# A change to a kernel

A Trainium2 kernel in raw Bass. Each change is traced through the code before it is run; then its result is given, and at the end why.

## The inputs

From the reference program:

~~~python
kernel_name = 'mk_adj_resnorm_d2_adj_r2_29b0ca'
~~~

The reference program's inputs, by name, type and shape:

~~~text
x: float32 [4096, 128]
adj: float32 [4096, 4096]
L0_gnn_W: float32 [128, 128]
L0_gnn_a: float32 [4, 64]
L1_gnn_x2: float32 [4096, 128]
L1_gnn_eps1: float32 [1]
L1_gnn_eps2: float32 [1]
L1_gnn_W1: float32 [3, 128, 128]
L1_gnn_b1: float32 [3, 128]
L1_gnn_W2: float32 [3, 128, 128]
L1_gnn_b2: float32 [3, 128]
L1_gnn_Wm: float32 [128, 256]
L1_gnn_bm: float32 [128]
~~~

## The kernel

This version passes the check below. Parts that the changes do not touch are left out, as marked.

~~~python
from contextlib import ExitStack
import concourse.bass as bass
from concourse import mybir
F32 = mybir.dt.float32
F16 = mybir.dt.float16
F8 = mybir.dt.float8e4
U8 = mybir.dt.uint8
I32 = mybir.dt.int32
ALU = mybir.AluOpType
ACT = mybir.ActivationFunctionType
X = mybir.AxisListType.X
RMAX = bass.bass_isa.ReduceOp.max
P = 128
Q = 32
NB = P // Q
K = 4
MASK_BYTE = 56.0
MASK_ONE = 1.0
STEP_GAIN = 2.0 ** 90
HP_TOP = 2.0 ** 15
# ... lines 21 to 29 stand in the diff
    N, F = x.shape
    H, FH = a.shape[0], a.shape[1] // 2
    NT = N // P
    NC = NT // K
    CH = K * P
    JB = N // NB
    G = FH + 1
# ... lines 37 to 39 left out
    ACC = AX + F
    BANK0 = 3 * HB
    L = w1.shape[0]
    with ExitStack() as ctx:
        def sb(name, shape, dt):
            return ctx.enter_context(nc.sbuf_tensor(name, shape, dt))
        def sem(name):
            return ctx.enter_context(nc.semaphore(name))
        KEPT = 2
        s_dram = nc.dram_tensor("s_rows", [H, N], F32).ap()
# ... lines 50 to 52 left out
        parts = sb("parts", [P, NT, 2, 2 * H * G + F], F16)
        mask = sb("mask", [P, 2 * K, NB * JB], F8)
        maskT = sb("maskT", [P, 2, NC, CH], I32)
        ring = sb("ring", [P, RING, H, CH], I32)
        s_all = sb("s_all", [P, 2, H, CH], F32)
        sums = sb("sums", [P, K, ACC], F32)
        ident = sb("ident", [P, P], F32)
        wext = sb("wext", [P, F + 2 * H], F32)
        ds = sb("ds", [P, NT, 2 * H], F32)
        dneg = sb("dneg", [P, NT, H], F32)
        dbig = sb("dbig", [P, NT, H], F32)
        uw = sb("uw", [P, 2, NT, H], F32)
        top = sb("top", [P, H + 1], F32)
        topall = sb("topall", [P, H + 1], F32)
        top_xw = sb("top_xw", [P, NC], F32)
        hscale = sb("hscale", [P, 1], F32)
        rden = sb("rden", [P, K, H], F32)
        x2top = sb("x2top", [P, 5], F32)
# ... lines 71 to 75 left out
        stats = sb("stats", [P, NT, 6], F32)
        moments = sb("moments", [P, K, 2], F32)
        mean = sb("mean", [P, NT], F32)
        spread = sb("spread", [P, NT], F32)
        var = sb("var", [P, NT], F32)
# ... lines 81 to 99 stand in the diff
        vz = flat_sums[:, ACC * K - 2 * NT * H:ACC * K].rearrange("p (q t h) -> p q t h", q=2, h=H)
# ... lines 101 to 109 stand in the diff
            "p (r k f) -> p r k f", r=2, f=F)
        hid = s_all[:].rearrange("p r h i -> p (r h) i")
        res = flat_sums[:, 0:3 * K * F].rearrange("p (r k f) -> p r k f", r=3, f=F)
        ring8 = ring[:].rearrange("p r h i -> p (r h i)").bitcast(U8).rearrange(
            "p (r h i k) -> p r h i k", r=RING, h=H, k=K)
# ... lines 115 to 124 left out
        gin_masks = [maskTf8[:, r] for r in range(2)] + ringTf8
# ... lines 126 to 132 left out
        s_stored = sem("s_stored")
        xw_top = sem("xw_top")
        s_landed = [sem(f"s_landed{r}") for r in range(2)]
        mask_stored = [sem(f"mask_stored{r}") for r in range(2)]
        x2s_stored = sem("x2s_stored")
        x2s_landed = [sem(f"x2s_landed{r}") for r in range(2)]
        ring_landed = sem("ring_landed")
        mask_landed = [sem(f"mask_landed{r}") for r in range(2)]
        out_stored = sem("out_stored")
# ... lines 142 to 151 stand in the diff
        exp_ready = sem("exp_ready")
        vz_scaled = sem("vz_scaled")
        part_ready = sem("part_ready")
        den_cols = sem("den_cols")
        first_ready = sem("first_ready")
        second_ready = sem("second_ready")
        turned = sem("turned")
        act_steps = sem("act_steps")
        dve_steps = sem("dve_steps")
        b_ready = sem("b_ready")
        b_used = sem("b_used")
# ... lines 163 to 181 left out
        x2_topall = sem("x2_topall")
        x2_scale = sem("x2_scale")
        x2_first = sem("x2_first")
        x2_second = sem("x2_second")
# ... lines 186 to 194 left out
        def wait(eng, s, value):
            if not isinstance(value, int) or value > 0:
                eng.wait_ge(s, value)
        def wait_apart(eng, counts):
            for q, v in counts:
                wait(eng, q, v)
            eng.sem_inc(passed, 1)
        def attention_chunks(eng, chunk):
            chunk(0, 0)
            chunk(1, 1)
            with eng.Fori(0, (NC - 4) // 2) as i:
                chunk(i * 2 + 2, 0)
                chunk(i * 2 + 3, 1)
# ... lines 208 to 214 stand in the diff
            with eng.Fori(0, (NC - KEPT) // 2) as i:
                step(i * 2 + 2, i * 2, 0)
                step(i * 2 + 3, i * 2 + 1, 1)
# ... lines 218 to 221 left out
        def combine_sums(eng, n, tiles, settle):
            for t in tiles:
                last = eng.tensor_tensor(full[:, t, :, 0:4:2, :], full[:, t, :, 0:4:2, :],
# ... lines 225 to 229 left out
            for q in range(2):
                last = eng.tensor_tensor(
# ... lines 232 to 239 left out
        def attention_output(eng, n, tiles):
            t0, t1 = tiles[0], tiles[-1] + 1
            return eng.tensor_tensor(g_out[:, t0:t1], full[:, t0:t1, :, 0, 0:FH],
                                     rden[:, t0:t1].unsqueeze(3).to_broadcast([P, t1 - t0, H, FH]), ALU.mult)
        steps = [(k, h) for k in range(K) for h in range(H)]
# ... lines 245 to 264 stand in the diff
                sp.dma_start(s_all[:, par, :, :], s_v[n].partition_broadcast(P)).then_inc(s_landed[par], 16)
            def store_x2_sums(n):
                sp.wait_ge(dve_evac, n * K + K)
                sp.dma_start(x2s_dram[n].rearrange("p (k f) -> p k f", k=K),
                             sums[:, :, AX:ACC]).then_inc(x2s_stored, 16)
            def load_chunk(n, par):
                early, last = (isinstance(n, int) and n == m for m in (1, NC - 1))
                if not last:
                    sp.wait_ge(turned, n * K)
                    sp.dma_start(mask_dram[n - 1], mask_v[1 - par]).then_inc(mask_stored[1 - par], 16)
                if not early:
                    sp.wait_ge(act_steps, (n - 1) * NC)
# ... lines 277 to 283 stand in the diff
                sp.dma_start(wraw[:, l, :], w1[l]).then_inc(gin_w_landed, 16)
                sp.dma_start(wraw[:, L + l, :], w2[l]).then_inc(gin_w_landed, 16)
            sp.dma_start(wraw[:, 2 * L:2 * L + 2, :],
                         wm.rearrange("o (q i) -> o q i", q=2)).then_inc(gin_w_landed, 16)
            with nc.allow_non_contiguous_dma("a bias per partition"):
                sp.dma_start(bias[:, 0:L], b1.rearrange("l f -> f l")).then_inc(gin_w_landed, 16)
                sp.dma_start(bias[:, L:2 * L], b2.rearrange("l f -> f l")).then_inc(gin_w_landed, 16)
            sp.dma_start(bm_all[:], bm.partition_broadcast(P)).then_inc(gin_w_landed, 16)
# ... lines 292 to 298 stand in the diff
                load_chunk(i * 2 + 2, 0)
                load_chunk(i * 2 + 3, 1)
            load_chunk(NC - 2, 0)
            load_chunk(NC - 1, 1)
            sp.wait_ge(turned, NC * K)
# ... lines 304 to 315 left out
            sp.wait_ge(b_used, NC * NC)
# ... lines 317 to 326 left out
            sp.dma_start(mask_v[0], mask_dram[2]).then_inc(mask_landed[0], 16)
# ... lines 328 to 330 left out
            sp.dma_start(mask_v[1], mask_dram[3]).then_inc(mask_landed[1], 16)
            load_x2_sums(3, 1)
            store(2, 0)
            for p in (6, 7):
                sp.wait_ge(gin_done, p - 1)
                sp.dma_start(mask_v[p % 2], mask_dram[p - KEPT]).then_inc(mask_landed[p % 2], 16)
# ... lines 337 to 340 left out
            sp.wait_ge(out_stored, NC * 16 * NB)
        @block.gpsimd
        def _(pool):
            pool.memset(ident[:], 0.0).then_inc(ident_zero, 1)
# ... lines 345 to 347 left out
            def load_chunk(n):
                for t in range(K):
                    if n >= 2:
                        pool.wait_ge(turned, (n - 2) * K + t + 1)
                    for b in (0, 2, 1, 3):
                        pool.dma_start(mask[b * Q:(b + 1) * Q, n % 2 * K + t, :].rearrange(
# ... lines 354 to 368 stand in the diff
                def settle(ins):
                    ins.then_inc(g_chain, 1)
                    made[0] += 1
# ... lines 372 to 382 left out
                                          ALU.max, ALU.add))
                pool.tensor_tensor(rows_of(xs, n, tiles), rows_of(xs, n, tiles), g_out[:, t0:t1],
                                   ALU.add).then_inc(x_added, 1)
# ... lines 386 to 391 stand in the diff
            for n in range(NC):
                if n + 3 < NC:
                    load_chunk(n + 3)
                combine(n, tuple(range(K)) if n < NC - 1 else pool_tiles)
        @block.tensor
        def _(pe):
            pe.wait_ge(ident_ready, 1)
            pe.wait_ge(x_landed, 16 * NB)
# ... lines 400 to 449 stand in the diff
                            wait_apart(pe, [(act_evac, n * K + (t + 1 - K)),
                                            (dve_evac, n * K + (t + 1 - K))])
                        for k in range(K):
                            cols = slice(t * P, (t + 1) * P)
                            for h in range(H):
# ... lines 455 to 475 stand in the diff
                        pe.wait_ge(hid_ready, n * (2 * L + 2) + 2 * l + q + 1)
                        pe.matmul(ps[:, 4 + q, :], wt[:, q * L + l, :], hid[:, 2 * q + l % 2, :],
                                  start=True, stop=True).then_inc(mlp_done, 1)
                def merge():
                    pe.wait_ge(hid_ready, n * (2 * L + 2) + 2 * L + 2)
                    wait(pe, sum_ready, n)
                    for k in range(K):
                        for q in range(2):
                            mm = pe.matmul(ps[:, 6, k * F:(k + 1) * F],
                                           hid[:, 2 * q + L % 2, k * P:(k + 1) * P], wt[:, 2 * L + q, :],
                                           start=(k == 0 and q == 0), stop=(q == 1), skip_group_check=True)
                    mm.then_inc(merged, 1)
                return [lambda l=l: layer(l) for l in range(L)] + [merge]
# ... lines 489 to 494 left out
            def turn_x2_sums(p, par):
                pe.wait_ge(x2s_landed[par], p * 8 + (16 - 8 * par))
                for k in range(K):
                    mm = pe.transpose(ps[:, 2 * par + 1, k * P:(k + 1) * P], x2s[:, par, k, :], ident[:])
                mm.then_inc(gin_done, 1)
            def gather(p, par, masks, landed, work, every):
                wait_apart(pe, [landed,
                                (hid_ready, p * (2 * L + 2) + (2 - 2 * (2 * L + 2)))])
                for c in range(NC):
                    add_neighbours(c, par, masks)
                    if work and c % every == every - 1:
                        work.pop(0)()
                turn_x2_sums(p, par)
            for p in range(KEPT):
                wait_apart(pe, [(act_evac, NC * K - K + p + 1)])
                for c in range(NC - 1):
                    wait_apart(pe, [(y_second, c + 1)])
                    add_neighbours(c, p, gin_masks[p])
            wait_apart(pe, [(act_evac, NC * K), (dve_evac, NC * K)])
            for p in range(KEPT):
                wait_apart(pe, [(y_second, NC)])
                add_neighbours(NC - 1, p, gin_masks[p])
# ... lines 517 to 571 stand in the diff
            def evacuate(n):
                wait(act, combined, n)
                for t in range(K):
                    act.wait_ge(acc_done, n * K + (t + 1))
                    act.activation(sums[:, t, 0:BANK0], ps[:, 2 * t, 0:BANK0],
# ... lines 577 to 598 stand in the diff
                    elu_exponential(n - 1)
            attention_chunks(act, compare)
            def root(made):
                act.wait_ge(var_ready, made)
                t = (made - 1) * (NT - K)
                act.activation(std[:, t:t + (NT - K if made == 1 else K)],
                               var[:, t:t + (NT - K if made == 1 else K)], ACT.Sqrt).then_inc(std_ready, 1)
            def y_first_part(c):
                act.wait_ge(y_ready, c + 1)
                act.activation(ypart[:, c, 0], xs[:, c * K:(c + 1) * K, :], ACT.Copy,
                               scale=Y_GAIN).then_inc(y_first, 1)
# ... lines 610 to 617 left out
            def gin_layers(n, c, par):
                act.wait_ge(gin_done, n + 1)
                for q in range(2):
                    wait(act, merged, n)
                    act.activation(hid[:, 2 * q, :], ps[:, 2 * par + q, :], ACT.Copy,
                                   scale=gain[:, q:q + 1]).then_inc(hid_ready, 1)
                for l in range(L):
                    for q in range(2):
                        act.wait_ge(mlp_done, n * 2 * L + 2 * l + q + 1)
                        act.activation(hid[:, 2 * q + (l + 1) % 2, :], ps[:, 4 + q, :], ACT.Relu,
                                       bias=bias[:, q * L + l:q * L + l + 1]).then_inc(hid_ready, 1)
# ... lines 629 to 633 left out
        def _(dve):
            links = [0]
            def link(ins):
                links[0] += 1
                ins.then_inc(chain, 1)
                dve.wait_ge(chain, links[0])
            dve.wait_ge(w_landed, 32)
            wv = wext[:, 0:F].rearrange("p (h f) -> p h f", h=H)
            for q, at in ((1, F), (0, F + H)):
                link(dve.tensor_tensor(w_a, wv, a_all[:, :, q * FH:(q + 1) * FH], ALU.mult))
# ... lines 644 to 676 stand in the diff
                    maskT[:, par, :, t * P:(t + 1) * P].rearrange("p c (b i) -> p b c i", b=NB),
                    mask[:, par * K + t, :].bitcast(I32).rearrange("p (b c w) -> p b c w", b=NB, w=Q)
                ).then_inc(turned, 1)
            dve.wait_ge(topall_ready, 1)
            dall = topall[:, 0:H].unsqueeze(1).to_broadcast([P, NT, H])
            link(dve.tensor_tensor(ds[:, :, H:2 * H], ds[:, :, H:2 * H], dall, ALU.add))
            dve.tensor_tensor(ds[:, :, 0:H], ds[:, :, 0:H], dall, ALU.subtract).then_inc(exp_ready, 1)
            dve.tensor_scalar(uw[:, 0], ds[:, :, H:2 * H], 1.0 - SLOPE, 0.0, ALU.mult,
                              ALU.min).then_inc(exp_ready, 1)
            dve.tensor_scalar(uw[:, 1], ds[:, :, H:2 * H], 1.0 - SLOPE, 0.0, ALU.mult,
# ... lines 687 to 707 stand in the diff
                for t in range(K):
                    dve.wait_ge(acc_done, n * K + (t + 1))
                    dve.tensor_copy(sums[:, t, BANK0:ACC], ps[:, 2 * t + 1, 0:ACC - BANK0]).then_inc(dve_evac, 1)
            def reciprocals(n, tiles=tuple(range(K)), made=0):
                t0, t1 = tiles[0], tiles[-1] + 1
                dve.tensor_scalar(rden[:, t0:t1], full[:, t0:t1, :, 0, FH], hscale[:, 0:1], None,
                                  ALU.mult).then_inc(den_scaled, 1)
                dve.wait_ge(den_scaled, n + (1 + made))
                return dve.reciprocal(rden[:, t0:t1], rden[:, t0:t1])
            def row_statistics(n):
                for k in range(K):
                    last = dve.bn_stats(stats[:, bass.ds(n * K + k, 1), :].rearrange("p a s -> p (a s)"),
                                        xs[:, bass.ds(n * K + k, 1), :].rearrange("p a f -> p (a f)"))
                return last
            def mask_group(n, par, c):
                m = n * NC + c
                dve.wait_ge(act_steps, m + 1)
# ... lines 725 to 728 left out
            def compare(n, par):
                first, second, final = (isinstance(n, int) and n == m for m in (0, 1, NC - 1))
                for c in range(NC):
                    m = n * NC + c
                    if first and c == 2:
                        dve.wait_ge(x2_second, 1)
                    if c == (2 if second else 3) and not first:
                        evacuate(n - 1)
                    wait(dve, b_used, m + (1 - RING))
                    if c == 0:
                        dve.wait_ge(*s_there(n, par))
                        dve.wait_ge(turned, n * K + K)
                    if first and c == 0:
                        dve.sem_inc(dve_steps, 1)
                    else:
                        for k, h in steps[act_count(n, c):]:
                            last = dve.tensor_scalar(
                                ring8[:, c % RING, h, :, k], s_all[:, par, h, :],
                                dneg[:, c * K + k, h:h + 1], MASK_BYTE, ALU.is_gt, ALU.mult)
# ... lines 748 to 753 stand in the diff
                    if c == 6 and not first:
                        dve.wait_ge(den_ready, n)
                        reciprocals(n - 1).then_inc(rden_ready, 1)
                    if c >= NC - K and not final:
                        if c == NC - K:
                            wait(dve, acc_done, n * K)
                            wait(dve, mask_stored[1 - par], n * 8 + (0 if first else 8 * par))
                        turn(n + 1, 1 - par, c - (NC - K))
                mask_group(n, par, NC - 1)
# ... lines 763 to 769 stand in the diff
                dve.tensor_tensor(mm, stats[:, t0:t1, 1], stats[:, t0:t1, 4], ALU.add)
                dve.tensor_tensor(dd, stats[:, t0:t1, 1], stats[:, t0:t1, 4], ALU.subtract)
                link(dve.tensor_tensor(vv, stats[:, t0:t1, 2], stats[:, t0:t1, 5], ALU.add))
                dve.tensor_scalar(mm, mm, 0.5, None, ALU.mult)
# ... lines 774 to 777 left out
            def y_rows(c):
                for t in range(c * K, (c + 1) * K):
                    last = dve.tensor_scalar(xs[:, t, :], xs[:, t, :], mean[:, t:t + 1], rstd[:, t:t + 1],
                                             ALU.subtract, ALU.mult)
                last.then_inc(y_ready, 1)
            def y_rest(c):
                dve.wait_ge(y_first, c + 1)
                dve.scalar_tensor_tensor(out=ypart[:, c, 1], in0=xs[:, c * K:(c + 1) * K, :], scalar=Y_GAIN,
                                         in1=ypart[:, c, 0], op0=ALU.mult,
                                         op1=ALU.subtract).then_inc(y_second, 1)
            dve.wait_ge(stats_ready, NC - 1)
            row_moments(0, NT - K)
            dve.wait_ge(gin_w_landed, 16 * (2 * L + 6))
# ... lines 791 to 802 left out
            dve.wait_ge(uw_ready, 2)
# ... lines 804 to 829 left out
            def finish(n, c, par):
                cen, o = res[:, 0], res[:, 2]
                base = links[0]
                wait(dve, o_ready, n)
                dve.wait_ge(merged, n + 1)
                dve.tensor_tensor(cen, ps[:, 6, :].rearrange("p (k f) -> p k f", k=K),
                                  xs[:, bass.ds(c * K, K), :], ALU.add).then_inc(sum_ready, 1)
                dve.wait_ge(sum_ready, n + 1)
                for k in range(K):
                    last = dve.bn_stats(stats[:, k, :], cen[:, k, :])
                last.then_inc(chain, 1)
                wait_apart(dve, [(chain, n * 2 + (base + 1))])
                for k in range(K):
                    last = dve.bn_aggr(moments[:, k, :], stats[:, k, :])
                last.then_inc(o_var, 1)
                dve.wait_ge(o_std, n + 1)
                dve.reciprocal(rstd[:, 0:K], std[:, 0:K]).then_inc(chain, 1)
                dve.wait_ge(chain, n * 2 + (base + 2))
                wait(dve, out_stored, n * (16 * NB))
# ... lines 849 to 874 left out
~~~

## The check

Each version is built for the chip and then run in the instruction-level simulator with its race detector on. The run must end, and the outputs must be finite and agree with the reference within bounds. A version can fail by a data race, a semaphore race, a deadlock, NaN or inf, wrong values, a read of memory that it has not written, or a refusal by the build. The simulator fills memory that was never written with NaN and refuses most reads of bytes that still belong to an earlier tile.

## Change 1, to the kernel above

~~~diff
--- before.py
+++ after.py
@@ -21,9 +21,10 @@
 Y_GAIN = 2.0 ** 10
 RING = 4
 PARTS = 3
-ACT_STEPS = 10
-ACT_FIRST = 9
-EARLY = 2
+GROUP = 8
+ACT_STEPS = 9
+ACT_FIRST = 10
+X2_FROM = 2
 SLOPE = 0.2
 LN_EPS = 1e-5
 def gat_gin_resnorm_kernel(nc, x, adj, w, a, x2, eps1, eps2, w1, b1, w2, b2, wm, bm, out):
@@ -81,19 +82,21 @@
         std = sb("std", [P, NT], F32)
         ln_eps = sb("ln_eps", [P, 1], F32)
         rstd = sb("rstd", [P, NT], F32)
+        third_part = sb("third_part", [P, GROUP * H * G], F32)
         ps = ctx.enter_context(nc.psum_tensor("ps", [P, 8, 512], F32))
         flat_ring = ring[:].rearrange("p r h i -> p (r h i)").bitcast(F32)
-        vz_part = parts[:, :, :, 0:2 * H * G].rearrange("p t r (q h g) -> p t r q h g", q=2, h=H)
+        group_parts = parts[:, :, :, 0:2 * H * G].rearrange("p t r (q n) -> p t r q n", q=2)
         head_parts = parts[:, :, :, 0:2 * H * G].rearrange("p t r (q h g) -> p t h q r g", q=2, h=H)
         z_x2_part = parts[:, :, :, H * G:2 * H * G + F]
         x2part = parts[:, :, :, 2 * H * G:2 * H * G + F].rearrange("p t r f -> p r t f")
         flat_parts = parts[:].rearrange("p t r n -> p (t r n)").bitcast(F32)
-        xT = flat_parts[:, 0:N]
-        wraw = flat_parts[:, N:N + (2 * L + 2) * P].rearrange("p (l n) -> p l n", n=P)
+        xT = mask[:, K:2 * K, :].rearrange("p s j -> p (s j)").bitcast(F32)
+        late = 2 * GROUP * (2 * H * G + F)
+        s_rows = flat_parts[0:H, late:late + N]
+        wraw = flat_parts[:, late + N:late + N + (2 * L + 2) * P].rearrange("p (l n) -> p l n", n=P)
         x2raw = flat_ring[:, RING * H * CH - NT * F:].rearrange("p (t f) -> p t f", f=F)
         xw = maskT[:, 1].bitcast(F32).rearrange("p c i -> p (c i)").rearrange(
             "p (t f) -> p t f", f=F)
-        s_rows = s_all[:].rearrange("p r h i -> p (r h i)")[0:H, :]
         flat_sums = sums[:].rearrange("p t n -> p (t n)")
         w_a = flat_sums[:, 0:F].rearrange("p (h f) -> p h f", h=H)
         a_all = flat_sums[:, F:F + H * 2 * FH].rearrange("p (h f) -> p h f", h=H)
@@ -101,9 +104,10 @@
         vz_den = flat_sums[:, ACC * K - 4 * NT * H:ACC * K - 2 * NT * H].rearrange(
             "p (q t h) -> p q t h", q=2, h=H)
         own = F + H * 2 * FH
-        part = [place.rearrange("p (t g) -> p t g", g=G) for place in (
-            flat_sums[:, own:own + NT * G], flat_sums[:, own + NT * G:own + 2 * NT * G],
-            flat_ring[:, H * CH:H * CH + NT * G])]
+        part = [place.rearrange("p (n g) -> p n g", g=G) for place in (
+            flat_sums[:, own:own + GROUP * H * G], flat_sums[:, own + GROUP * H * G:own + 2 * GROUP * H * G],
+            third_part[:])]
+        w_src_all = flat_sums[:, own:own + H * P].rearrange("p (h n) -> p h n", h=H)
         ypart = mask[:, 0:K, :].rearrange("p s j -> p (s j)").bitcast(F16).rearrange(
             "p (c q k f) -> p c q k f", q=2, k=K, f=F)
         x2s = mask[:, K:2 * K, :].rearrange("p s j -> p (s j)").bitcast(F32)[:, 0:2 * K * F].rearrange(
@@ -142,10 +146,21 @@
         ident_zero = sem("ident_zero")
         ident_ready = sem("ident_ready")
         topall_ready = sem("topall_ready")
-        wext_ready = sem("wext_ready")
-        pe_pro = sem("pe_pro")
-        act_pro = sem("act_pro")
-        dve_pro = sem("dve_pro")
+        w_src_ready = sem("w_src_ready")
+        xt_turned = sem("xt_turned")
+        xt_even = sem("xt_even")
+        xt_odd = sem("xt_odd")
+        s_first_sums = sem("s_first_sums")
+        s_first = sem("s_first")
+        xw_sums = sem("xw_sums")
+        xw_ready = sem("xw_ready")
+        ds_ready = sem("ds_ready")
+        dbig_ready = sem("dbig_ready")
+        top_ready = sem("top_ready")
+        wt_turned = sem("wt_turned")
+        wt_ready = sem("wt_ready")
+        s_row_sums = sem("s_row_sums")
+        s_row_ready = sem("s_row_ready")
         chain = sem("chain")
         vz_ready = sem("vz_ready")
         uw_ready = sem("uw_ready")
@@ -208,7 +223,9 @@
             chunk(NC - 2, 0)
             chunk(NC - 1, 1)
         def s_there(n, par):
-            return s_landed[par], (n + (2 - par)) * 8
+            if isinstance(n, int) and n == 0:
+                return s_first, 1
+            return s_landed[par], (n + par) * 8
         def gin_chunks(eng, step):
             for p in range(KEPT):
                 step(p, NC - KEPT + p, p)
@@ -245,20 +262,16 @@
         def act_count(n, c):
             if not (isinstance(n, int) and n == 0):
                 return ACT_STEPS
-            return len(steps) if c == 0 else ACT_FIRST if c < NC - K else ACT_STEPS
+            return len(steps) if c == 0 else ACT_FIRST
         pool_tiles, dve_tiles = (0,), tuple(range(1, K))
-        def operand(eng, j):
-            h, q = j // 2, j % 2
-            eng.tensor_copy(part[j % PARTS][:, :, FH], vz_den[:, q, :, h]).then_inc(den_cols, 1)
-            eng.tensor_tensor(part[j % PARTS][:, :, 0:FH], xw[:, :, h * FH:(h + 1) * FH],
-                              vz[:, q, :, h:h + 1].to_broadcast([P, NT, FH]),
-                              ALU.mult).then_inc(part_ready, 1)
+        def operand_tiles(j):
+            return slice(j // 2 * GROUP, (j // 2 + 1) * GROUP)
         block = ctx.enter_context(nc.Block())
         @block.sync
         def _(sp):
             sp.dma_start(wext[:, 0:F], w).then_inc(w_landed, 16)
             sp.dma_start(a_all, a.partition_broadcast(P)).then_inc(w_landed, 16)
-            for b in range(NB):
+            for b in (0, 2, 1, 3):
                 sp.dma_start(xs[b * Q:(b + 1) * Q, :, :].rearrange("p (c k) f -> p c (k f)", k=K),
                              x_v[b]).then_inc(x_landed, 16)
             def load_s(n, par):
@@ -277,7 +290,7 @@
                     sp.wait_ge(dve_steps, (n - 1) * NC)
                     load_s(n, par)
                     store_x2_sums(n - 2)
-            for b in range(NB):
+            for b in (0, 2, 1, 3):
                 sp.dma_start(x2raw[b * Q:(b + 1) * Q, :, :].rearrange("p (c k) f -> p c (k f)", k=K),
                              x2_v[b]).then_inc(x2_landed, 16)
             for l in range(L):
@@ -292,7 +305,6 @@
             sp.dma_start(eps_all[:, 0:1], eps1.partition_broadcast(P)).then_inc(gin_w_landed, 16)
             sp.dma_start(eps_all[:, 1:2], eps2.partition_broadcast(P)).then_inc(gin_w_landed, 16)
             sp.wait_ge(s_stored, 16)
-            load_s(0, 0)
             load_s(1, 1)
             load_chunk(1, 1)
             with sp.Fori(0, (NC - 4) // 2) as i:
@@ -354,15 +366,10 @@
                             "w (b j) -> w b j", b=NB), adj_v[n, t, b]).then_inc(adj_landed[n % 2 * K + t], 16)
             pool.wait_ge(x_landed, 16 * NB)
             load_chunk(0)
+            pool.wait_ge(top_ready, 1)
+            pool.partition_all_reduce(topall[:], top[:], P, RMAX).then_inc(topall_ready, 1)
             pool.wait_ge(x2_top, 1)
             pool.partition_all_reduce(x2top[:, 1:2], x2top[:, 0:1], P, RMAX).then_inc(x2_topall, 1)
-            pool.wait_ge(dve_pro, NC + 1)
-            pool.partition_all_reduce(topall[:], top[:], P, RMAX).then_inc(topall_ready, 1)
-            pool.wait_ge(vz_scaled, 1)
-            pool.wait_ge(pe_pro, 3 * NC)
-            for j in range(2 * H):
-                wait(pool, second_ready, j + 1 - PARTS)
-                operand(pool, j)
             def combine(n, tiles=tuple(range(K))):
                 base = n * 5
                 made = [0]
@@ -386,6 +393,7 @@
                 wait_apart(pool, [(x_added, n + 1), (elu_exp, n + 1)])
                 pool.tensor_tensor(rows_of(xs, n, tiles), rows_of(xs, n, tiles), neg[:, t0:t1],
                                    ALU.add).then_inc(combined, 1)
+            pool.wait_ge(s_row_sums, 2)
             load_chunk(1)
             load_chunk(2)
             pool.wait_ge(uw_ready, 2)
@@ -400,50 +408,61 @@
             for g in range(NC):
                 for k in range(K):
                     last = pe.transpose(ps[:, g, k * P:(k + 1) * P], xs[:, g * K + k, :], ident[:])
-                last.then_inc(pe_pro, 1)
-            pe.wait_ge(wext_ready, 1)
+                last.then_inc(xt_turned, 1)
+            pe.wait_ge(w_src_ready, 1)
+            pe.wait_ge(xt_even, 2)
+            pe.wait_ge(xt_odd, 2)
+            for h in range(H):
+                last = pe.matmul(ps[:, h, :], w_src_all[:, h, :], xT[:, 0:CH], start=True, stop=True)
+            last.then_inc(s_first_sums, 1)
+            def hp_bank(g):
+                return 2 * ((g + 2) % 4)
             for g in range(NC):
-                pe.wait_ge(act_pro, g + 1)
-                if g >= 4:
-                    pe.wait_ge(act_pro, NC + g - 4 + 1)
-                    pe.wait_ge(dve_pro, g - 4 + 1)
-                if g == 0:
-                    pe.wait_ge(act_pro, NC)
+                if g < 2:
+                    pe.wait_ge(xt_even, g + 3)
+                    pe.wait_ge(xt_odd, g + 3)
+                elif g < 4:
+                    pe.wait_ge(s_first, 1)
+                else:
+                    pe.wait_ge(xw_ready, g - 3)
+                    pe.wait_ge(ds_ready, g - 3)
                 for half in range(2):
-                    bank = 2 * (g % 4) + half
                     for k in range(2):
                         t = g * K + 2 * half + k
-                        last = pe.matmul(ps[:, bank, k * 256:k * 256 + F + 2 * H], xT[:, t * P:(t + 1) * P],
-                                         wext[:], start=(k == 0), stop=(k == 1), skip_group_check=True)
-                last.then_inc(pe_pro, 1)
-            for g in range(NC):
-                pe.wait_ge(act_pro, NC + 4 + g // 2 + 1)
-                pe.wait_ge(dve_pro, 4 + g // 2 + 1)
-                pe.matmul(ps[0:H, g, :], wext[:, F + H:F + 2 * H], xT[:, g * CH:(g + 1) * CH],
-                          start=True, stop=True).then_inc(pe_pro, 1)
+                        last = pe.matmul(ps[:, hp_bank(g) + half, k * 256:k * 256 + F + 2 * H],
+                                         xT[:, t * P:(t + 1) * P], wext[:], start=(k == 0), stop=(k == 1),
+                                         skip_group_check=True)
+                last.then_inc(xw_sums, 1)
             pe.wait_ge(gin_w_landed, 16 * (2 * L + 6))
-            pe.wait_ge(act_pro, 2 * NC + 2)
+            pe.wait_ge(xw_ready, 5)
+            pe.wait_ge(ds_ready, 5)
             for j in range(2 * L + 2):
-                last = pe.transpose(ps[:, j // 4, (j % 4) * P:(j % 4 + 1) * P], wraw[:, j, :], ident[:])
-            last.then_inc(pe_pro, 1)
-            pe.wait_ge(act_pro, 3 * NC + 1)
-            def add_x2(par, t, c, k, start, stop):
+                last = pe.transpose(ps[:, 4 + j // 4, (j % 4) * P:(j % 4 + 1) * P], wraw[:, j, :], ident[:])
+            last.then_inc(wt_turned, 1)
+            pe.wait_ge(xw_ready, NC)
+            pe.wait_ge(ds_ready, NC)
+            for half in range(2):
+                if half == 1:
+                    pe.wait_ge(wt_ready, 1)
+                for g in range(half * 4, half * 4 + 4):
+                    last = pe.matmul(ps[0:H, g, :], wext[:, F + H:F + 2 * H], xT[:, g * CH:(g + 1) * CH],
+                                     start=True, stop=True)
+                last.then_inc(s_row_sums, 1)
+            pe.wait_ge(s_row_ready, 2)
+            def add_x2(par, t, c, k, stop):
                 for q in range(2):
                     mm = pe.matmul(ps[:, 2 * t + 1, HB + H * G:HB + H * G + F],
                                    maskTf8[:, par, c, t * P:(t + 1) * P, k], x2part[:, q, c * K + k, :],
-                                   start=(start and q == 0), stop=stop, skip_group_check=True)
+                                   start=False, stop=stop and q == 1, skip_group_check=True)
                 return mm
-            wait_apart(pe, [(x2_second, 1)])
-            for t in range(K):
-                wait_apart(pe, [(turned, t + 1)])
-                for c in range(NC):
-                    for k in range(K):
-                        add_x2(0, t, c, k, c == 0 and k == 0, c == NC - 1 and k == K - 1)
-            pe.wait_ge(second_ready, 2 * H)
             def attend(n, par):
                 first = isinstance(n, int) and n == 0
                 for c in range(NC):
                     m = n * NC + c
+                    if first and c % 2 == 0:
+                        pe.wait_ge(second_ready, c + 2)
+                    if first and c == X2_FROM:
+                        pe.wait_ge(x2_second, 1)
                     wait_apart(pe, [(b_ready, m + 1)])
                     for t in range(K):
                         if c == 0:
@@ -455,21 +474,25 @@
                                 bank, at = (2 * t, h * HB) if h < 3 else (2 * t + 1, 0)
                                 mm = pe.matmul(ps[:, bank, at:at + HB], ringf8[:, c % RING, h, cols, k],
                                                head_parts[:, c * K + k, h],
-                                               start=(c == 0 and k == 0 and
-                                                      (h == 0 or h == 3 and not first)),
+                                               start=(c == 0 and k == 0 and (h == 0 or h == 3)),
                                                stop=(c == NC - 1 and k == K - 1), skip_group_check=True)
                             if t == K - 1 and k == K - 1:
                                 mm.then_inc(b_used, 1)
                             done = c == NC - 1 and k == K - 1
-                            width = H * G if first else H * G + F
+                            width = H * G if first and c < X2_FROM else H * G + F
                             for r in range(2):
                                 mm = pe.matmul(ps[:, 2 * t + 1, HB:HB + width],
                                                maskTf8[:, par, c, cols, k],
                                                z_x2_part[:, c * K + k, r, 0:width],
                                                start=False, stop=done, skip_group_check=True)
-                        if c == NC - 1:
+                        if done and first:
+                            for c2 in range(X2_FROM):
+                                for k in range(K):
+                                    mm = add_x2(par, t, c2, k, c2 == X2_FROM - 1 and k == K - 1)
+                        if done:
                             mm.then_inc(acc_done, 1)
-            attention_chunks(pe, attend)
+            for n in range(NC):
+                attend(n, n % 2)
             def layers(n):
                 def layer(l):
                     for q in range(2):
@@ -517,55 +540,75 @@
                 turn_x2_sums(p, p)
             gather(2, 0, gin_masks[2], (ring_landed, 16), layers(0) + layers(1), 1)
             gather(3, 1, gin_masks[3], (ring_landed, 32), layers(2), 2)
-            with pe.Fori(0, (NC - 4) // 2) as i:
-                gather(i * 2 + 4, 0, gin_masks[0], (mask_landed[0], i * 16 + 16), layers(i * 2 + 3), 2)
-                gather(i * 2 + 5, 1, gin_masks[1], (mask_landed[1], i * 16 + 16), layers(i * 2 + 4), 2)
+            for p in range(4, NC):
+                gather(p, p % 2, gin_masks[p % 2], (mask_landed[p % 2], (p // 2 - 1) * 16), layers(p - 1), 2)
             for step in layers(NC - 1):
                 step()
         @block.scalar
         def _(act):
+            for g in range(0, NC, 2):
+                act.wait_ge(xt_turned, g + 1)
+                act.activation(xT[:, g * CH:(g + 1) * CH], ps[:, g, :], ACT.Copy).then_inc(xt_even, 1)
+            act.wait_ge(s_first_sums, 1)
+            act.activation(s_all[:, 0, :, :], ps[:, 0:H, :], ACT.Copy).then_inc(s_first, 1)
             for g in range(NC):
-                act.wait_ge(pe_pro, g + 1)
-                act.activation(xT[:, g * CH:(g + 1) * CH], ps[:, g, :], ACT.Copy).then_inc(act_pro, 1)
-            for g in range(NC):
-                act.wait_ge(pe_pro, NC + g + 1)
-                for half in range(2):
-                    t = g * K + 2 * half
-                    last = act.activation(
-                        xw[:, t:t + 2, :],
-                        ps[:, 2 * (g % 4) + half, :].rearrange("p (k n) -> p k n", k=2)[:, :, 0:F], ACT.Copy)
-                last.then_inc(act_pro, 1)
-            for g in range(NC):
-                act.wait_ge(pe_pro, 2 * NC + g + 1)
-                act.activation(s_rows[:, g * CH:(g + 1) * CH], ps[0:H, g, :], ACT.Copy).then_inc(act_pro, 1)
-            act.wait_ge(act_pro, 3 * NC)
-            act.dma_start(s_dram, s_rows).then_inc(s_stored, 16)
-            act.wait_ge(exp_ready, 1)
-            act.activation(vz[:, 0], ds[:, :, 0:H], ACT.Exp).then_inc(vz_ready, 1)
-            act.activation(vz[:, 1], ds[:, :, 0:H], ACT.Exp, scale=SLOPE).then_inc(vz_ready, 1)
-            act.wait_ge(exp_ready, 3)
-            act.activation(uw[:, 0], uw[:, 0], ACT.Exp).then_inc(uw_ready, 1)
-            act.activation(uw[:, 1], uw[:, 1], ACT.Exp, scale=-1.0).then_inc(uw_ready, 1)
-            act.wait_ge(pe_pro, 3 * NC + 1)
+                act.wait_ge(xw_sums, g + 1)
+                bank = 2 * ((g + 2) % 4)
+                act.activation(
+                    xw[:, g * K:(g + 1) * K, :],
+                    ps[:, bank:bank + 2, :].rearrange("p b (k n) -> p (b k) n", k=2)[:, :, 0:F],
+                    ACT.Copy).then_inc(xw_ready, 1)
+            act.wait_ge(wt_turned, 1)
             act.activation(wt[:].rearrange("p l n -> p (l n)"),
-                           ps[:, 0:2, :].rearrange("p b n -> p (b n)"), ACT.Copy).then_inc(act_pro, 1)
+                           ps[:, 4:6, :].rearrange("p b n -> p (b n)"), ACT.Copy).then_inc(wt_ready, 1)
             def greater(n, par, c, k, h):
                 return act.activation(ringf8[:, c % RING, h, :, k], s_all[:, par, h, :], ACT.Relu,
                                       bias=dbig[:, c * K + k, h:h + 1], scale=STEP_GAIN, saturate=False)
-            act.wait_ge(x2_scale, 1)
-            act.activation(x2part[:, 0], x2raw, ACT.Copy, scale=x2top[:, 2:3]).then_inc(x2_first, 1)
-            for j in range(2 * H):
-                h, q = j // 2, j % 2
+            def first_parts(j):
                 act.wait_ge(den_cols, j + 1)
                 act.wait_ge(part_ready, j + 1)
-                act.activation(vz_part[:, :, 0, q, h, :], part[j % PARTS],
+                act.activation(group_parts[:, operand_tiles(j), 0, j % 2, :],
+                               part[j % PARTS].rearrange("p (t h) g -> p t (h g)", h=H),
                                ACT.Copy).then_inc(first_ready, 1)
-                if j >= 2:
-                    if j == 2:
-                        wait_apart(act, [s_there(0, 0)])
-                    for k, h in steps[EARLY * (j - 2):EARLY * (j - 1)]:
-                        greater(0, 0, 0, k, h)
-            act.wait_ge(act_pro, 3 * NC + 1)
+            def compare_first():
+                act.wait_ge(dbig_ready, 1)
+                act.wait_ge(s_first, 1)
+                for k, h in steps[0:4]:
+                    greater(0, 0, 0, k, h)
+                act.wait_ge(exp_ready, 1)
+                act.activation(vz[:, 0], ds[:, :, 0:H], ACT.Exp).then_inc(vz_ready, 1)
+                act.activation(vz[:, 1], ds[:, :, 0:H], ACT.Exp, scale=SLOPE).then_inc(vz_ready, 1)
+                act.wait_ge(exp_ready, 3)
+                act.activation(uw[:, 0], uw[:, 0], ACT.Exp).then_inc(uw_ready, 1)
+                act.activation(uw[:, 1], uw[:, 1], ACT.Exp, scale=-1.0).then_inc(uw_ready, 1)
+                for k, h in steps[4:10]:
+                    greater(0, 0, 0, k, h)
+                for half in range(2):
+                    act.wait_ge(s_row_sums, half + 1)
+                    act.activation(s_rows[:, half * 4 * CH:(half + 1) * 4 * CH],
+                                   ps[0:H, half * 4:(half + 1) * 4, :].rearrange("p b n -> p (b n)"),
+                                   ACT.Copy).then_inc(s_row_ready, 1)
+                    first_parts(half)
+                act.wait_ge(s_row_ready, 2)
+                act.dma_start(s_dram, s_rows).then_inc(s_stored, 16)
+                for k, h in steps[10:]:
+                    last = greater(0, 0, 0, k, h)
+                last.then_inc(act_steps, 1)
+                for c in range(1, NC):
+                    if c == 1:
+                        act.wait_ge(x2_scale, 1)
+                        act.activation(x2part[:, 0], x2raw, ACT.Copy, scale=x2top[:, 2:3]).then_inc(x2_first, 1)
+                    if c == 2:
+                        act.wait_ge(x2_second, 1)
+                    if 2 <= c < 5:
+                        if c == 3:
+                            act.wait_ge(s_stored, 16)
+                        first_parts(2 * c - 2)
+                        first_parts(2 * c - 1)
+                    wait(act, b_used, c + (1 - RING))
+                    for k, h in steps[:act_count(0, c)]:
+                        last = greater(0, 0, c, k, h)
+                    last.then_inc(act_steps, 1)
             def elu_exponential(n):
                 act.wait_ge(neg_ready, n + 1)
                 act.activation(neg, neg, ACT.Exp).then_inc(elu_exp, 1)
@@ -577,22 +620,20 @@
                                    ACT.Copy).then_inc(act_evac, 1)
             def compare(n, par):
                 first, second, final = (isinstance(n, int) and n == m for m in (0, 1, NC - 1))
+                if first:
+                    compare_first()
+                    return
                 for c in range(NC):
                     m = n * NC + c
-                    if first and c == 1:
-                        act.wait_ge(second_ready, 2 * H)
-                    if first and c == 2:
-                        act.wait_ge(x2_second, 1)
-                    if c == 0 and not (isinstance(n, int) and n < 2):
+                    if c == 0 and not second:
                         elu_exponential(n - 2)
-                    if c == (2 if second else 3) and not first:
+                    if c == (2 if second else 3):
                         evacuate(n - 1)
                     counts = [(b_used, m + (1 - RING))]
                     if c == 0:
                         counts.append(s_there(n, par))
                     wait_apart(act, counts)
-                    begin = EARLY * (2 * H - 2) if first and c == 0 else 0
-                    for k, h in steps[begin:act_count(n, c)]:
+                    for k, h in steps[:act_count(n, c)]:
                         last = greater(n, par, c, k, h)
                     last.then_inc(act_steps, 1)
                 if final:
@@ -644,33 +685,34 @@
                 last = dve.tensor_reduce(wext[:, at:at + H], w_a, X, ALU.add)
                 if q == 1:
                     link(last)
-            last.then_inc(wext_ready, 1)
+            link(last)
+            for h in range(H):
+                last = dve.tensor_copy(w_src_all[:, h, :], wext[:, F + H + h:F + H + h + 1].to_broadcast([P, P]))
+            last.then_inc(w_src_ready, 1)
             dve.memset(ln_eps[:], LN_EPS)
+            for g in range(1, NC, 2):
+                dve.wait_ge(xt_turned, g + 1)
+                dve.tensor_copy(xT[:, g * CH:(g + 1) * CH], ps[:, g, :]).then_inc(xt_odd, 1)
+            for g in range(NC):
+                dve.wait_ge(xw_sums, g + 1)
+                dve.wait_ge(xw_ready, g + 1)
+                bank = 2 * ((g + 2) % 4)
+                dve.tensor_copy(
+                    ds[:, g * K:(g + 1) * K, :],
+                    ps[:, bank:bank + 2, :].rearrange("p b (k n) -> p (b k) n", k=2)[:, :, F:F + 2 * H]
+                ).then_inc(ds_ready, 1)
+                dve.tensor_reduce(top_xw[:, g:g + 1], xw[:, g * K:(g + 1) * K, :].rearrange("p t f -> p (t f)"),
+                                  X, ALU.max, apply_absolute_value=True).then_inc(xw_top, 1)
+            dve.wait_ge(ds_ready, NC)
+            dve.wait_ge(xw_top, NC)
+            dve.tensor_scalar(dbig[:], ds[:, :, 0:H], STEP_GAIN, None, ALU.mult).then_inc(dbig_ready, 1)
+            dve.tensor_reduce(top[:, H:H + 1], top_xw[:], X, ALU.max)
+            dve.tensor_reduce(top[:, 0:H], ds[:, :, 0:H].rearrange("p t h -> p h t"), X,
+                              ALU.max).then_inc(top_ready, 1)
+            link(dve.tensor_scalar(dneg[:], ds[:, :, 0:H], -1.0, None, ALU.mult))
             dve.wait_ge(x2_landed, 16 * NB)
             dve.tensor_reduce(x2top[:, 0:1], x2raw.rearrange("p t f -> p (t f)"), X, ALU.max,
                               apply_absolute_value=True).then_inc(x2_top, 1)
-            for g in range(NC):
-                dve.wait_ge(act_pro, NC + g + 1)
-                for half in range(2):
-                    t = g * K + 2 * half
-                    last = dve.tensor_copy(
-                        ds[:, t:t + 2, :],
-                        ps[:, 2 * (g % 4) + half, :].rearrange("p (k n) -> p k n", k=2)[:, :, F:F + 2 * H])
-                last.then_inc(dve_pro, 1)
-                dve.tensor_reduce(top_xw[:, g:g + 1], xw[:, g * K:(g + 1) * K, :].rearrange("p t f -> p (t f)"),
-                                  X, ALU.max, apply_absolute_value=True).then_inc(xw_top, 1)
-            dve.wait_ge(dve_pro, NC)
-            dve.wait_ge(xw_top, NC)
-            dve.tensor_reduce(top[:, H:H + 1], top_xw[:], X, ALU.max)
-            dve.tensor_reduce(top[:, 0:H], ds[:, :, 0:H].rearrange("p t h -> p h t"), X,
-                              ALU.max).then_inc(dve_pro, 1)
-            dve.wait_ge(x2_topall, 1)
-            link(dve.tensor_scalar(x2top[:, 1:2], x2top[:, 1:2], 1e-30, None, ALU.max))
-            dve.tensor_scalar(x2top[:, 4:5], x2top[:, 1:2], 1.0 / (HP_TOP * MASK_ONE), None, ALU.mult)
-            link(dve.tensor_scalar(x2top[:, 3:4], x2top[:, 1:2], 1.0 / HP_TOP, None, ALU.mult))
-            dve.reciprocal(x2top[:, 2:3], x2top[:, 3:4]).then_inc(x2_scale, 1)
-            dve.tensor_scalar(dneg[:], ds[:, :, 0:H], -1.0, None, ALU.mult)
-            link(dve.tensor_scalar(dbig[:], ds[:, :, 0:H], STEP_GAIN, None, ALU.mult))
             def turn(n, par, t):
                 dve.wait_ge(adj_landed[par * K + t], n * (8 * NB) + (16 - 8 * par) * NB)
                 dve.transpose(
@@ -687,21 +729,51 @@
                               ALU.max).then_inc(exp_ready, 1)
             link(dve.tensor_scalar(topall[:, H:H + 1], topall[:, H:H + 1], 1e-30, None, ALU.max))
             link(dve.reciprocal(hscale[:], topall[:, H:H + 1]))
-            turn(0, 0, 0)
+            dve.wait_ge(x2_topall, 1)
+            link(dve.tensor_scalar(x2top[:, 1:2], x2top[:, 1:2], 1e-30, None, ALU.max))
+            dve.tensor_scalar(x2top[:, 4:5], x2top[:, 1:2], 1.0 / (HP_TOP * MASK_ONE), None, ALU.mult)
+            link(dve.tensor_scalar(x2top[:, 3:4], x2top[:, 1:2], 1.0 / HP_TOP, None, ALU.mult))
+            dve.reciprocal(x2top[:, 2:3], x2top[:, 3:4]).then_inc(x2_scale, 1)
             dve.wait_ge(vz_ready, 2)
             link(dve.tensor_scalar(vz_den, vz, HP_TOP, None, ALU.mult))
-            dve.tensor_scalar(vz, vz_den, hscale[:, 0:1], None, ALU.mult).then_inc(vz_scaled, 1)
-            turn(0, 0, 1)
-            dve.wait_ge(x2_first, 1)
-            dve.scalar_tensor_tensor(out=x2part[:, 1], in0=x2raw, scalar=x2top[:, 2:3], in1=x2part[:, 0],
-                                     op0=ALU.mult, op1=ALU.subtract).then_inc(x2_second, 1)
-            for j in range(2 * H):
-                h, q = j // 2, j % 2
-                if j in (4, 6):
-                    turn(0, 0, j // 2)
+            link(dve.tensor_scalar(vz, vz_den, hscale[:, 0:1], None, ALU.mult))
+            def product(j):
+                q = j % 2
+                if j >= PARTS:
+                    dve.wait_ge(second_ready, j + 1 - PARTS)
+                dve.tensor_copy(part[j % PARTS][:, :, FH], vz_den[:, q, operand_tiles(j), :].rearrange(
+                    "p t h -> p (t h)")).then_inc(den_cols, 1)
+                dve.tensor_tensor(part[j % PARTS][:, :, 0:FH],
+                                  xw[:, operand_tiles(j), :].rearrange("p t (h f) -> p (t h) f", h=H),
+                                  vz[:, q, operand_tiles(j), :].rearrange("p t h -> p (t h)").unsqueeze(2)
+                                  .to_broadcast([P, GROUP * H, FH]), ALU.mult).then_inc(part_ready, 1)
+            def second_parts(j):
                 dve.wait_ge(first_ready, j + 1)
-                dve.tensor_tensor(vz_part[:, :, 1, q, h, :], part[j % PARTS], vz_part[:, :, 0, q, h, :],
+                dve.tensor_tensor(group_parts[:, operand_tiles(j), 1, j % 2, :],
+                                  part[j % PARTS].rearrange("p (t h) g -> p t (h g)", h=H),
+                                  group_parts[:, operand_tiles(j), 0, j % 2, :],
                                   ALU.subtract).then_inc(second_ready, 1)
+            def open_stage():
+                for j in range(2):
+                    product(j)
+                for t in range(K):
+                    turn(0, 0, t)
+                for j in range(2):
+                    second_parts(j)
+                for j in range(2, 4):
+                    product(j)
+            def feed_first_chunk(c):
+                if c == 1:
+                    dve.wait_ge(x2_first, 1)
+                    dve.scalar_tensor_tensor(out=x2part[:, 1], in0=x2raw, scalar=x2top[:, 2:3],
+                                             in1=x2part[:, 0], op0=ALU.mult,
+                                             op1=ALU.subtract).then_inc(x2_second, 1)
+                if 2 <= c < 5:
+                    for j in (2 * c - 2, 2 * c - 1):
+                        second_parts(j)
+                if 2 <= c < 4:
+                    for j in (2 * c, 2 * c + 1):
+                        product(j)
             def evacuate(n):
                 wait(dve, combined, n)
                 wait(dve, x2s_stored, n * 16)
@@ -748,6 +820,8 @@
                         last.then_inc(dve_steps, 1)
                     if c > 0:
                         mask_group(n, par, c - 1)
+                    if first:
+                        feed_first_chunk(c)
                     if c == 1 and not (isinstance(n, int) and n < 2):
                         dve.wait_ge(combined, n - 1)
                         row_statistics(n - 2).then_inc(stats_ready, 1)
@@ -763,7 +837,7 @@
                 if final:
                     dve.wait_ge(combined, n)
                     row_statistics(n - 1).then_inc(stats_ready, 1)
-            dve.wait_ge(second_ready, 2 * H)
+            open_stage()
             attention_chunks(dve, compare)
             def row_moments(t0, t1):
                 mm, dd, vv = mean[:, t0:t1], spread[:, t0:t1], var[:, t0:t1]
~~~

### Trace

1. Hunks in order.
- Constants: `GROUP`, `ACT_STEPS` 9, `ACT_FIRST` 10, `X2_FROM` 2.
- Views: `third_part` is new. `xT` moves to `mask[:, K:2 * K]`. `s_rows` and `wraw` move to the late half of `parts`. `part[0]`, `part[1]` and `w_src_all` lie in `sums`.
- Semaphores: `pe_pro`, `act_pro`, `dve_pro` are split into named ones.
- `s_there`: chunk 0 uses `s_first`; the others use `(n + par) * 8`.
- `act_count` and `operand_tiles` change.
- SP: row-block order changes and `load_s(0, 0)` goes.
- Pool: operand making goes; `load_chunk(1)` waits on `s_row_sums`.
- PE: new prologue in banks 0-7. `attend` waits on `second_ready` and adds the early x2 products late. Loops are unrolled.
- ACT: new prologue and `compare_first`.
- DVE: prologue, `open_stage`, `feed_first_chunk`.

2. Sizes. The bank and chunk arithmetic fits H=4, FH=32, G=33, F=128, N=4096, NT=32, NC=8, K=4, CH=512, L=3. One tile of `parts` is 2*392 F16, which is 392 words of fp32, so `flat_parts` holds 12544 words. `late = 2 * 8 * 392 = 6272` is the start of tile 16. `s_rows` is words 6272 to 10368 on partitions 0-3 (tiles 16 to 26), and `wraw` is 10368 to 11392 (tiles 26 to 29). Both fit. `xT` needs 16384 bytes, and `K * 4096` F8 bytes is exactly that.

3. In `sums`, `own` = 384, and two parts of 8*4*33 = 1056 words end at 2496. ACC = 788, so `vz_den` begins at 3152-512 = 2640. There is no overlap. `w_src_all` (384 to 896) lies under `part[0]`, but PE reads it before `s_first_sums`, and `product(0)` runs only after `vz_ready`, which ACT signals after waiting on that semaphore. This closes. `third_part` adds 4224 bytes; the full SBUF total includes omitted allocations and cannot be formed.

4. PSUM prologue. Do the first sums overwrite a live bank? Banks 0-3 need `xt_even` 2 (chunks 0, 2) and `xt_odd` 2 (chunks 1, 3), and both are waited for. `hp_bank` gives 4, 6, 0, 2, 4, 6, 0, 2. g=0 waits for counts of 3, freeing banks 4 and 5. g=1 waits for 4, freeing 6 and 7. g=2 and g=3 wait for `s_first`. g=4 waits for `xw_ready` and `ds_ready` 1, and g=7 for 4. DVE reads each bank pair after `pe`'s sums and after `dve.wait_ge(xw_ready, g + 1)`, so ACT and DVE do not collide in a bank. The `wraw` transposes in banks 4 and 5 wait for 5 (g=4 drained). Row sums wait for NC, and half 1 for `wt_ready`. `attend` starts after `s_row_ready` 2. All close.

5. Does `load_chunk(1)` overwrite `xT` early? Pool waits `s_row_sums` 2, incremented by the last PE reader, and the Trainium skill (TensorE page) states that matmuls complete in program order. This closes.

6. `s_there`. n=1: `s_landed[1]` 16. n=2: `s_landed[0]` 16, the first load in slot 0 now that `load_s(0, 0)` is gone. n=3: 32; n=4: 32. The load for n=2 waits for `act_steps` 8, and `compare_first` gives one at c=0 and seven more. The counts agree. The w source columns, broadcast to 128 stationary columns, give the same row on every partition, as a broadcast load would.

7. Feeding of groups. `open_stage`: products 0, 1, turns, second parts 0, 1, products 2, 3; product 3 needs `second_ready` 1. ACT does `first_parts(0)` and `(1)` between the row copies. Chunk 2 gives parts 2, 3 and products 4, 5 (`second_ready` 2, 3). Chunk 3 gives parts 4, 5 and products 6, 7. Chunk 4 gives parts 6, 7. PE waits for 2, 4, 6, 8 at c = 0, 2, 4, 6, matching groups of two chunks. At c=1, DVE's `mask_group(0,0,0)` needs `act_steps` 1, already given. ACT's `x2_scale` comes before `open_stage` on DVE. There is no cycle.

8. x2 columns. The start matmul of h=3 at c=0 clears bank 2t+1, so the first x2 product overwrites and later ones add. Chunks 0 and 1 are supplied by `add_x2` after the last k of chunk 7, before `acc_done`. No contribution is lost. `x2raw` occupies ring slots 2 and 3; ACT's c=2 write follows `act.wait_ge(x2_second, 1)`, and DVE reads it at c=1. This closes.

9. Who else writes the bytes of `s_rows`? The row DMA is `act.dma_start(s_dram, s_rows).then_inc(s_stored, 16)`. Its source is still read until `s_stored` reaches 16. ACT waits for it only in `if c == 3: act.wait_ge(s_stored, 16)`, before `first_parts(4)`, the first operand copy into tiles 16-23. Yet at c=1 ACT runs
`act.activation(x2part[:, 0], x2raw, ACT.Copy, scale=x2top[:, 2:3])`.
`x2part` is `parts[:, :, :, 2 * H * G:2 * H * G + F]`: every tile 0-31, every partition, columns 264 to 392. For tile 16, r=0 that is words 6272+132 to 6272+196 of `flat_parts`, which are `s_rows` words 132 to 196 on partitions 0-3. The same holds through tile 26. So the x2 copy overwrites bytes that the DMA reads.

10. Does anything order the two? The copy is preceded by `act.wait_ge(x2_scale, 1)`. `x2_scale` comes from DVE after `x2_topall`, which comes from Pool after `x2_top`, which needs `x2_landed`. None of these waits on `s_stored`. Between the DMA and the copy, ACT issues six comparisons with no wait. SP waits on `s_stored` but then signals through `s_landed[1]`, which ACT first needs for chunk 1 of the outer loop. The DMA page of the Trainium skill gives the completion semaphore as the ordering that exists; issuing the DMA from ACT's own queue is not completion. DVE's `x2part[:, 1]` write waits on `x2_first` only, and is equally unordered. The suspicion stands.

11. `wraw` under the same copy: PE's reads end at `wt_turned`, which ACT waited for. This closes. `first_parts(2)` and `(3)` touch tiles 8-15 only, also clear.

12. Weighing. The banks, counts and feeding hold together, and no cycle was found. The fault is a write of `x2part[:, 0]` at c=1 against the outstanding DMA read of `s_rows`, with the wait placed two chunks too late. The missing order is present on every schedule, even if the six comparisons often leave the DMA time to end; a race detector that follows orderings should report it before any value is compared. The residual doubt is whether the detector counts an access that has already finished in simulated time. The forecast is a data race.

Verdict before the run: it fails with a data race (chance of passing: 14 in 100).

### Result

The version failed with a data race.

~~~text
RaceCondition: Single-core race (core 0)
WRITE(parts) without proper synchronization with prior op READ(parts) that updates s_stored to 16, but this WRITE only waited on s_stored >= 0. The prior op is SDMA packets on HWDGE queue of Activation (qActDynamicHW) engines 0,1,2,3 (#0 on engine 0).
Prior Instruction I-8034 : ACT DMACopy wait:S[s_row_ready]>=2 out=[dt.float32@s_rows_set:[[4096, 4], [1, 4096]]] in=[dt.float32@parts_set+6272:[[12544, 4], [1, 4096]]] queue=qActDynamicHW mode=Copy oob_is_err=True cce_op=AluOpType.bypass single_packet=False ant_dge_precooked=True  update:S[s_stored]+=16
Current Instruction I-8042 : ACT Activation wait:S[x2_scale]>=1 out=[dt.float16@parts_set+264:[[25088, 128], [784, 32], [1, 128]]] in=[dt.float32@ring_set+4096:[[8192, 128], [1, 4096]], 0, dt.float32@x2top_set+2:[[5, 128], [1, 1]], 0] func=ActivationFunctionType.Copy  update:S[x2_first]++1
~~~

## Trying a fix

Step 9 of the trace found this. I-8034 is the row DMA from word 6272 of `parts`, which owes `s_stored` 16; I-8042 is the `x2part[:, 0]` copy, which waits only on `x2_scale`. The repair moves the wait for `s_stored` from c == 3 to c == 1.

~~~diff
--- before.py
+++ after.py
@@ -597,4 +597,5 @@
                 for c in range(1, NC):
                     if c == 1:
+                        act.wait_ge(s_stored, 16)
                         act.wait_ge(x2_scale, 1)
                         act.activation(x2part[:, 0], x2raw, ACT.Copy, scale=x2top[:, 2:3]).then_inc(x2_first, 1)
@@ -602,6 +603,4 @@
                         act.wait_ge(x2_second, 1)
                     if 2 <= c < 5:
-                        if c == 3:
-                            act.wait_ge(s_stored, 16)
                         first_parts(2 * c - 2)
                         first_parts(2 * c - 1)
~~~

The copy now starts after all 16 increments of the row DMA. DVE's `x2part[:, 1]` write follows through `x2_first`, and `first_parts(4)` comes later on ACT. No cycle arises: the DMA is already issued and needs nothing later from ACT. No count or space total changes. What remains is a second fault behind the first, in the shared views, the unrolled loops or left-out lines; a pass is more likely than not. Chance of passing: 80 in 100.

The patched version passed the check.

The run confirms that waiting for `s_stored` at c == 1 removes the race and brings no deadlock; the patched version was not run on a chip. The patch cures the fault. It gives up the overlap of the row DMA with ACT's work from the x2 copy up to c == 3. The two hunks ran together, so neither is proven alone.

## Why change 1 failed

The deciding rule is from the DMA page of the Trainium skill: the full completion semaphore is what shows that a DMA has finished. Before the change `s_rows` lay in `s_all`, where the x2 parts could not touch it, and SP waited for `s_stored` before it loaded `s_all` again. On a chip a late DMA read would send x2 bits to `s_dram`, so harm is possible; the six comparisons in between may often hide it.

The trace in hindsight. The forecast before the first run was right. Steps 9 and 10 decided it: the overlap at tile 16, then the absence of any path from `s_stored` to the x2 copy. Step 7 misplaces one call: only `first_parts(0)` lies between the two row copies, and `first_parts(1)` follows the second; its finding of no cycle is unaffected. Step 3's ACC = 788 rests on a left-out line. The result settles step 12's doubt about whether the checker reports this pair, and the patched version's pass supports the bank, count and no-cycle findings of steps 4 to 8.

To carry over. When a DMA's source is moved into a buffer shared with other data, list every later write to that buffer, strided views over all tiles included, and check that each compute write among them that touches the bytes the DMA reads, on whichever engine, is ordered after the DMA's completion, for instance by a wait for its full completion count.
